# A change to a kernel

A Trainium2 kernel in Tile for eight cores. Each change is traced through the code before it is run; then its result is given, and at the end why.

## The inputs

From the reference program:

~~~python
kernel_name = 'mk_xattn_seq_d1_seqx_r2_fa052a'
~~~

The reference program's inputs, by name, type and shape, before any split over the cores:

~~~text
x: bfloat16 [16, 512, 640]
ctx_2048: bfloat16 [16, 512, 1024]
L0_xattn_to_q_w: bfloat16 [640, 640]
L0_xattn_to_k_w: bfloat16 [1024, 640]
L0_xattn_to_v_w: bfloat16 [1024, 640]
L0_xattn_to_k_object_w: bfloat16 [1024, 640]
L0_xattn_to_v_object_w: bfloat16 [1024, 640]
L0_xattn_to_k_others_w: bfloat16 [1024, 640]
L0_xattn_to_v_others_w: bfloat16 [1024, 640]
L0_xattn_to_k_ip_w: bfloat16 [1024, 640]
L0_xattn_to_v_ip_w: bfloat16 [1024, 640]
L0_xattn_to_out_w: bfloat16 [640, 640]
L0_xattn_to_out_b: bfloat16 [640]
~~~

## The kernel

This version passes the check below.

~~~python
from contextlib import ExitStack
import concourse.bass as bass
from concourse import mybir
from concourse.libnrt import (
    PhysicalAddress,
    get_dma_mask_from_physical,
    logical_to_physical_core_id,
)
from concourse.masks import make_identity
BF = mybir.dt.bfloat16
F32 = mybir.dt.float32
AF = mybir.ActivationFunctionType
ALU = mybir.AluOpType
AX = mybir.AxisListType
PFX = "L0_xattn_to_"
SCALE = 32.0 ** -0.5
GROUPS = [list(range(8))]
SEGS = [("txt", 0, 77), ("obj", 77, 81), ("oth", 81, 85), ("ip", 85, 512)]
WK = {"txt": PFX + "k_w", "obj": PFX + "k_object_w", "oth": PFX + "k_others_w", "ip": PFX + "k_ip_w"}
WV = {"txt": PFX + "v_w", "obj": PFX + "v_object_w", "oth": PFX + "v_others_w", "ip": PFX + "v_ip_w"}
def input_shard_spec():
    allc = ("core_a", "core_b", "hbm")
    return {"x": (allc, None, None), "ctx_2048": (allc, None, None)}
def send_to_rank0(tc, cc, sem, gather, src, slot_of, store):
    for arm in tc.SwitchCoreId([mybir.EngineType.Pool, mybir.EngineType.SP], n=256):
        rank = arm.logical % 8
        first = arm.logical - rank
        node = arm.node_id_4
        me = int(arm) % 128
        zero = logical_to_physical_core_id(first, node, trn_type="TRN2")
        if rank == 0:
            total = 0
            for r in range(1, 8):
                ps = logical_to_physical_core_id(first + r, node, trn_type="TRN2")
                total += bin(get_dma_mask_from_physical(ps, zero)).count("1")
            cc.wait_inc(sem, total, acquire=[gather])
            store()
        else:
            pa = PhysicalAddress.from_phys(zero, node_id=node)
            cc.remote_dma(
                slot_of(rank), src, remote_sem=sem, pid=pa.pnc, routing_id=pa.rid,
                dma_engine_mask=get_dma_mask_from_physical(me, zero),
            )
def plain_attention(tc, ins, emit_out):
    nc = tc.nc
    x, ctx = ins["x"], ins["ctx_2048"]
    with ExitStack() as st:
        cst = st.enter_context(tc.tile_pool(name="pl_c", bufs=1))
        wp = st.enter_context(tc.tile_pool(name="pl_w", bufs=2))
        io = st.enter_context(tc.tile_pool(name="pl_io", bufs=1))
        wk = st.enter_context(tc.tile_pool(name="pl_t", bufs=2))
        ps = st.enter_context(tc.tile_pool(name="pl_ps", bufs=2, space=bass.MemoryType.PSUM))
        ident = cst.tile([128, 128], BF, name="pl_ident")
        make_identity(nc, ident[:])
        wq = cst.tile([128, 5, 640], BF, name="pl_wq")
        nc.sync.dma_start(out=wq[:], in_=ins[PFX + "q_w"].rearrange("(k p) n -> p k n", p=128))
        wo = cst.tile([128, 5, 640], BF, name="pl_wo")
        nc.sync.dma_start(out=wo[:], in_=ins[PFX + "out_w"].rearrange("(k p) n -> p k n", p=128))
        bias = cst.tile([128, 640], BF, name="pl_bias")
        nc.sync.dma_start(out=bias[:], in_=ins[PFX + "out_b"][:].unsqueeze(0).to_broadcast([128, 640]))
        for b in range(2):
            xs = io.tile([128, 4, 640], BF, name="pl_xs")
            nc.sync.dma_start(out=xs[:], in_=x[b].rearrange("(t p) c -> p t c", p=128))
            cs = io.tile([128, 4, 1024], BF, name="pl_cs")
            nc.sync.dma_start(out=cs[:], in_=ctx[b].rearrange("(t p) c -> p t c", p=128))
            xT = io.tile([128, 5, 512], BF, name="pl_xT")
            cT = io.tile([128, 8, 512], BF, name="pl_cT")
            for dst, srct, n in ((xT, xs, 5), (cT, cs, 8)):
                for k in range(n):
                    for t in range(4):
                        pt = ps.tile([128, 128], BF, name="pl_tp")
                        nc.tensor.transpose(pt[:], srct[:, t, k * 128:(k + 1) * 128], ident[:])
                        nc.vector.tensor_copy(dst[:, k, t * 128:(t + 1) * 128], pt[:])
            QT = io.tile([128, 5, 512], BF, name="pl_QT")
            KT = io.tile([128, 5, 512], BF, name="pl_KT")
            for c in range(5):
                pq = ps.tile([128, 512], F32, name="pl_mm")
                for k in range(5):
                    nc.tensor.matmul(pq[:], wq[:, k, c * 128:(c + 1) * 128], xT[:, k, :], start=(k == 0), stop=(k == 4))
                nc.scalar.copy(QT[:, c, :], pq[:])
            V = io.tile([128, 4, 640], BF, name="pl_V")
            cTm = io.tile([128, 8, 4, 128], BF, name="pl_cTm")
            nc.vector.memset(cTm[:], 0.0)
            for si, (s, lo, hi) in enumerate(SEGS):
                h1 = min(hi, 128)
                nc.vector.tensor_copy(cTm[:, :, si, lo:h1], cT[:, :, lo:h1])
            for s, lo, hi in SEGS:
                w = wp.tile([128, 8, 640], BF, name="pl_wkv")
                nc.sync.dma_start(out=w[:], in_=ins[WK[s]].rearrange("(k p) n -> p k n", p=128))
                for c in range(5):
                    pk = ps.tile([128, 512], F32, name="pl_mm")
                    for k in range(8):
                        nc.tensor.matmul(pk[:, lo:hi], w[:, k, c * 128:(c + 1) * 128], cT[:, k, lo:hi], start=(k == 0), stop=(k == 7))
                    nc.scalar.copy(KT[:, c, lo:hi], pk[:, lo:hi])
            vacc = io.tile([128, 640], F32, name="pl_vacc")
            for si, (s, lo, hi) in enumerate(SEGS):
                w = wp.tile([128, 8, 640], BF, name="pl_wkv")
                nc.sync.dma_start(out=w[:], in_=ins[WV[s]].rearrange("(k p) n -> p k n", p=128))
                for t in range(4 if s == "ip" else 1):
                    for h0 in (0, 320):
                        pv = ps.tile([128, 512], F32, name="pl_mm")
                        for k in range(8):
                            lhs = cTm[:, k, si, :] if t == 0 else cT[:, k, t * 128:(t + 1) * 128]
                            nc.tensor.matmul(pv[:, :320], lhs, w[:, k, h0:h0 + 320], start=(k == 0), stop=(k == 7))
                        if t > 0:
                            nc.vector.tensor_copy(V[:, t, h0:h0 + 320], pv[:, :320])
                        elif si == 0:
                            nc.vector.tensor_copy(vacc[:, h0:h0 + 320], pv[:, :320])
                        elif si < 3:
                            nc.vector.tensor_tensor(vacc[:, h0:h0 + 320], pv[:, :320], vacc[:, h0:h0 + 320], ALU.add)
                        else:
                            nc.vector.tensor_tensor(V[:, 0, h0:h0 + 320], pv[:, :320], vacc[:, h0:h0 + 320], ALU.add)
            for qt in range(4):
                attn = wk.tile([128, 640], BF, name="pl_attn")
                for h in range(20):
                    g, r0 = h // 4, 32 * (h % 4)
                    s_ps = ps.tile([128, 512], F32, name="pl_mm")
                    nc.tensor.matmul(s_ps[:], QT[r0:r0 + 32, g, qt * 128:(qt + 1) * 128], KT[r0:r0 + 32, g, :], start=True, stop=True)
                    m = wk.tile([128, 4], F32, name="pl_m")
                    for si, (s, lo, hi) in enumerate(SEGS):
                        nc.vector.tensor_reduce(m[:, si:si + 1], s_ps[:, lo:hi], AX.X, ALU.max)
                    nm = wk.tile([128, 4], F32, name="pl_nm")
                    nc.vector.tensor_scalar(nm[:], m[:], -SCALE, None, ALU.mult)
                    l = wk.tile([128, 4], F32, name="pl_l")
                    p = wk.tile([128, 512], BF, name="pl_p")
                    for si, (s, lo, hi) in enumerate(SEGS):
                        nc.scalar.activation(p[:, lo:hi], s_ps[:, lo:hi], AF.Exp, bias=nm[:, si:si + 1], scale=SCALE, accum_out=l[:, si:si + 1])
                    rl = wk.tile([128, 4], F32, name="pl_rl")
                    nc.vector.reciprocal(rl[:], l[:])
                    pn = wk.tile([128, 512], BF, name="pl_pn")
                    for si, (s, lo, hi) in enumerate(SEGS):
                        nc.vector.tensor_scalar(pn[:, lo:hi], p[:, lo:hi], rl[:, si:si + 1], None, ALU.mult)
                    pt = ps.tile([128, 4, 128], BF, name="pl_tp")
                    for t in range(4):
                        nc.tensor.transpose(pt[:, t, :], pn[:, t * 128:(t + 1) * 128], ident[:])
                    pT = wk.tile([128, 4, 128], BF, name="pl_pT")
                    nc.vector.tensor_copy(pT[:], pt[:])
                    po = ps.tile([128, 32], F32, name="pl_po")
                    for t in range(4):
                        nc.tensor.matmul(po[:], pT[:, t, :], V[:, t, h * 32:(h + 1) * 32], start=(t == 0), stop=(t == 3))
                    nc.scalar.copy(attn[:, h * 32:(h + 1) * 32], po[:])
                pa = ps.tile([128, 5, 128], BF, name="pl_tp")
                for k in range(5):
                    nc.tensor.transpose(pa[:, k, :], attn[:, k * 128:(k + 1) * 128], ident[:])
                aT = wk.tile([128, 5, 128], BF, name="pl_aT")
                nc.vector.tensor_copy(aT[:], pa[:])
                ob = wk.tile([128, 640], BF, name="pl_ob", bufs=3)
                xb = wk.tile([128, 640], F32, name="pl_xb")
                nc.vector.tensor_tensor(xb[:], xs[:, qt, :], bias[:], ALU.add)
                for h0 in (0, 320):
                    pj = ps.tile([128, 512], F32, name="pl_mm")
                    for k in range(5):
                        nc.tensor.matmul(pj[:, :320], aT[:, k, :], wo[:, k, h0:h0 + 320], start=(k == 0), stop=(k == 4))
                    nc.vector.tensor_tensor(ob[:, h0:h0 + 320], pj[:, :320], xb[:, h0:h0 + 320], ALU.add)
                emit_out(b, qt, ob)
Q_W, OUT_W, OUT_B = PFX + "q_w", PFX + "out_w", PFX + "out_b"
KSEG = ["txt", "obj", "oth"]
def fast_attention(tc, ins, emit_out):
    nc = tc.nc
    x, ctx = ins["x"], ins["ctx_2048"]
    st = ExitStack()
    cst = st.enter_context(tc.tile_pool(name="c", bufs=1))
    big = st.enter_context(tc.tile_pool(name="big", bufs=6))
    r_p = st.enter_context(tc.tile_pool(name="r", bufs=78))
    t_p = st.enter_context(tc.tile_pool(name="t", bufs=3))
    o_p = st.enter_context(tc.tile_pool(name="o", bufs=2))
    s_ps = st.enter_context(tc.tile_pool(name="sps", bufs=5, space=bass.MemoryType.PSUM))
    m_ps = st.enter_context(tc.tile_pool(name="mps", bufs=3, space=bass.MemoryType.PSUM))
    def row():
        return r_p.tile([128, 512], BF, name="R")
    def big_tile(shape=(128, 8, 640)):
        return big.tile(list(shape), BF, name="big")
    rl_all = cst.tile([128, 8, 20, 4], F32, name="rl_all")
    xn = [cst.tile([128, 4, 640], BF, name=f"xn{b}") for b in range(2)]
    wq = cst.tile([128, 5, 640], BF, name="wq")
    bias = cst.tile([128, 640], BF, name="bias")
    def load_x(eng, b):
        for h in range(2):
            eng.dma_start(out=xn[b][:, 2 * h:2 * h + 2], in_=x[b, 256 * h:256 * h + 256].rearrange("(t p) c -> p t c", p=128))
    def load_ctx(eng, dst, b):
        v = ctx[b].rearrange("(qb qi) (cb r) -> cb qi qb r", qi=32, cb=4)
        for cb in range(4):
            eng.dma_start(out=dst[32 * cb:32 * cb + 32], in_=v[cb])
    def load_w(eng, name):
        w = big_tile()
        v = ins[name].rearrange("(cb t ci) n -> cb ci t n", cb=4, t=8)
        for cb in range(4):
            eng.dma_start(out=w[32 * cb:32 * cb + 32], in_=v[cb])
        return w
    load_x(nc.sync, 0)
    nc.scalar.dma_start(out=wq[:], in_=ins[Q_W].rearrange("(t p) n -> p t n", p=128))
    cs = [big_tile((128, 16, 256)), None]
    load_ctx(nc.sync, cs[0], 0)
    wkip = load_w(nc.sync, WK["ip"])
    wvip = load_w(nc.sync, WV["ip"])
    cs[1] = big_tile((128, 16, 256))
    load_ctx(nc.sync, cs[1], 1)
    load_x(nc.sync, 1)
    wk = {s: load_w(nc.sync, WK[s]) for s in KSEG}
    wv = {s: load_w(nc.sync, WV[s]) for s in KSEG}
    wo = big_tile((128, 5, 640))
    nc.sync.dma_start(out=wo[:], in_=ins[OUT_W].rearrange("(t p) n -> p t n", p=128))
    nc.sync.dma_start(out=bias[:], in_=ins[OUT_B][:].unsqueeze(0).to_broadcast([128, 640]))
    ident = cst.tile([128, 128], BF, name="ident")
    make_identity(nc, ident[:])
    rem = cst.tile([128, 8, 86], BF, name="rem")
    txt = cst.tile([128, 8, 154], BF, name="txt")
    sml = cst.tile([128, 8, 96], BF, name="sml")
    oo = cst.tile([128, 8, 16], BF, name="oo")
    vip = [cst.tile([128, 3, 20, 33], BF, name=f"vip{b}") for b in range(2)]
    vmix = [cst.tile([128, 4, 20, 33], BF, name=f"vmix{b}") for b in range(2)]
    srem = cst.tile([128, 20, 33], BF, name="srem")
    stxt = cst.tile([128, 20, 33], BF, name="stxt")
    ssml = cst.tile([128, 20, 33], BF, name="ssml")
    nc.gpsimd.memset(sml[:], 0.0)
    cT = [[], []]
    for b in range(2):
        for t in range(8):
            c = row()
            nc.vector.transpose(c[:].rearrange("p (a c) -> p a c", c=32), cs[b][:, :, t * 32:(t + 1) * 32])
            cT[b].append(c)
            nc.gpsimd.tensor_copy(txt[:, t, b * 77:(b + 1) * 77], c[:, 0:77])
            nc.gpsimd.tensor_copy(oo[:, t, :].rearrange("p (s b n) -> p s b n", s=2, b=2)[:, :, b, :], c[:, 77:85].rearrange("p (s n) -> p s n", s=2))
            nc.gpsimd.tensor_copy(rem[:, t, b * 43:(b + 1) * 43], c[:, 469:512])
    nc.gpsimd.tensor_copy(sml[:, :, 0:26], txt[:, :, 128:154])
    nc.gpsimd.tensor_copy(sml[:, :, 32:40], oo[:, :, 0:8])
    nc.gpsimd.tensor_copy(sml[:, :, 64:72], oo[:, :, 8:16])
    for v in vmix:
        nc.gpsimd.memset(v[:], 0.0)
    for v in vip:
        nc.gpsimd.memset(v[:, :, :, 32:33], 1.0)
    for v in (srem, stxt, ssml):
        nc.gpsimd.memset(v[:, :, 32:33], 1.0)
    xT, QT, KT = {}, {}, {}
    def evac(eng, out, in_):
        (eng.copy if eng is nc.scalar else eng.tensor_copy)(out, in_)
    def x_transpose(b, k, eng):
        ps = m_ps.tile([128, 512], BF, name="mm")
        for t in range(4):
            nc.tensor.transpose(ps[:, t * 128:(t + 1) * 128], xn[b][:, t, k * 128:(k + 1) * 128], ident[:])
        xT[b, k] = row()
        evac(eng, xT[b, k][:], ps[:])
    def q_proj(b, ct, eng):
        ps = m_ps.tile([128, 512], F32, name="mm")
        for k in range(5):
            nc.tensor.matmul(ps[:], wq[:, k, ct * 128:(ct + 1) * 128], xT[b, k][:], start=(k == 0), stop=(k == 4))
        QT[b, ct] = row()
        evac(eng, QT[b, ct][:], ps[:])
    def k_tile(b, ct):
        if (b, ct) not in KT:
            KT[b, ct] = row()
        return KT[b, ct]
    def k_ip(b, ct, eng):
        ps = m_ps.tile([128, 512], F32, name="mm")
        for k in range(8):
            nc.tensor.matmul(ps[:, :427], wkip[:, k, ct * 128:(ct + 1) * 128], cT[b][k][:, 85:512], start=(k == 0), stop=(k == 7))
        evac(eng, k_tile(b, ct)[:, :427], ps[:, :427])
    def k_small(ct):
        ps = m_ps.tile([128, 512], F32, name="mm")
        v = ps[:, :170].rearrange("p (b n) -> p b n", b=2)
        for s, lo, n, src in (("txt", 0, 77, txt[:, :, :]), ("obj", 77, 4, oo[:, :, 0:8]), ("oth", 81, 4, oo[:, :, 8:16])):
            for k in range(8):
                nc.tensor.matmul(v[:, :, lo:lo + n], wk[s][:, k, ct * 128:(ct + 1) * 128], src[:, k, :].rearrange("p (b n) -> p b n", b=2), start=(k == 0), stop=(k == 7))
        for b in range(2):
            nc.vector.tensor_copy(k_tile(b, ct)[:, 427:512], v[:, b, :])
    def v_block(lhs, w, m, dst, h0):
        ps = m_ps.tile([128, 512], F32, name="mm")
        for k in range(8):
            nc.tensor.matmul(ps[:m, :320], lhs(k), w[:, k, h0:h0 + 320], start=(k == 0), stop=(k == 7))
        nc.vector.tensor_copy(dst[:m, h0 // 32:h0 // 32 + 10, 0:32], ps[:m, :320].rearrange("p (h d) -> p h d", d=32))
    def v_small(h0):
        ps = m_ps.tile([128, 512], F32, name="mm")
        for k in range(8):
            for j, s in enumerate(KSEG):
                nc.tensor.matmul(ps[32 * j:32 * j + 32, :320], sml[:, k, 32 * j:32 * j + 32], wv[s][:, k, h0:h0 + 320], start=(k == 0), stop=(k == 7), tile_position=(0, 32 * j))
        nc.vector.tensor_copy(ssml[:96, h0 // 32:h0 // 32 + 10, 0:32], ps[:96, :320].rearrange("p (h d) -> p h d", d=32))
    def v_moves():
        for b in range(2):
            nc.sync.dma_start(out=vmix[b][0:43, 0], in_=srem[b * 43:(b + 1) * 43])
        nc.sync.dma_start(out=vmix[0][43:120, 1], in_=stxt[0:77])
        nc.sync.dma_start(out=vmix[1][43:94, 1], in_=stxt[77:128])
        nc.sync.dma_start(out=vmix[1][94:120, 1], in_=ssml[0:26])
        for b in range(2):
            nc.sync.dma_start(out=vmix[b][120:124, 2], in_=ssml[32 + 4 * b:36 + 4 * b])
            nc.sync.dma_start(out=vmix[b][124:128, 3], in_=ssml[64 + 4 * b:68 + 4 * b])
    P = {}
    def burst(b, qh, g, pair):
        tiles = [s_ps.tile([128, 2, 256], F32, name="s") for _ in range(4)]
        qs = slice(qh * 256, qh * 256 + 256)
        for i in range(2):
            kt = 2 * pair + i
            for j in range(4):
                r = slice(32 * j, 32 * j + 32)
                nc.tensor.matmul(tiles[j][:, i, :], KT[b, g][r, kt * 128:(kt + 1) * 128], QT[b, g][r, qs], start=True, stop=True)
        for j in range(4):
            p = row()
            nc.scalar.activation(p[:].rearrange("p (a c) -> p a c", a=2), tiles[j][:], AF.Exp, scale=SCALE)
            P[b, qh, g, pair, j] = p
    attn = {}
    def pv(b, g, qt):
        if g == 0:
            attn[b, qt] = o_p.tile([128, 640], BF, name="attn", bufs=4)
        t = t_p.tile([128, 4, 4, 32], BF, name="t")
        n = b * 4 + qt
        qh, q0 = qt // 2, (qt % 2) * 128
        for u in range(2):
            ps = m_ps.tile([128, 512], F32, name="mm")
            o = ps[:, :264].rearrange("p (h s d) -> p h s d", h=2, s=4)
            for i in range(2):
                j = 2 * u + i
                h = 4 * g + j
                def lhs(kt):
                    a = (kt % 2) * 256 + q0
                    return P[b, qh, g, kt // 2, j][:, a:a + 128]
                nc.tensor.matmul(o[:, i], lhs(3), vmix[b][:, :, h, :], start=True, stop=False)
                for kt in range(3):
                    nc.tensor.matmul(o[:, i, 0, :], lhs(kt), vip[b][:, kt, h, :], start=False, stop=(kt == 2))
            rl = rl_all[:, n, 4 * g + 2 * u:4 * g + 2 * u + 2, :]
            nc.vector.reciprocal(rl, o[:, :, :, 32])
            nc.vector.tensor_tensor(t[:, 2 * u:2 * u + 2], o[:, :, :, 0:32], rl.unsqueeze(3).to_broadcast([128, 2, 4, 32]), ALU.mult)
        t2 = t_p.tile([128, 4, 2, 32], BF, name="t2")
        nc.vector.tensor_tensor(t2[:], t[:, :, 0:2, :], t[:, :, 2:4, :], ALU.add)
        nc.vector.tensor_tensor(attn[b, qt][:, g * 128:(g + 1) * 128].rearrange("p (h d) -> p h d", d=32), t2[:, :, 0, :], t2[:, :, 1, :], ALU.add)
    def out_proj(b, qt):
        xb = o_p.tile([128, 640], F32, name="xb")
        nc.gpsimd.tensor_tensor(xb[:], xn[b][:, qt, :], bias[:], ALU.add)
        pt = m_ps.tile([128, 5, 128], BF, name="mm")
        for k in range(5):
            nc.tensor.transpose(pt[:, k, :], attn[b, qt][:, k * 128:(k + 1) * 128], ident[:])
        aT = o_p.tile([128, 5, 128], BF, name="aT")
        nc.vector.tensor_copy(aT[:], pt[:])
        ob = o_p.tile([128, 640], BF, name="ob", bufs=3)
        for h0 in (0, 320):
            ps = m_ps.tile([128, 512], F32, name="mm")
            for k in range(5):
                nc.tensor.matmul(ps[:, :320], aT[:, k, :], wo[:, k, h0:h0 + 320], start=(k == 0), stop=(k == 4))
            nc.vector.tensor_tensor(ob[:, h0:h0 + 320], ps[:, :320], xb[:, h0:h0 + 320], ALU.add)
        emit_out(b, qt, ob)
    bursts = [(0, 0, g, 0) for g in range(5)] + [(0, 0, g, 1) for g in range(5)]
    bursts += [(b, qh, g, pair) for b, qh in ((0, 1), (1, 0), (1, 1)) for g in range(5) for pair in range(2)]
    items = []
    def add(cost, first, last, fn, *a):
        items.append((cost, first, last, fn, a))
    def vip_items(b):
        for t in range(3):
            for h0 in (0, 320):
                add(1.32, 0, 99, v_block, lambda k, t=t: cT[b][k][:, 85 + t * 128:213 + t * 128], wvip, 128, vip[b][:, t], h0)
    for ct in range(1, 5):
        add(1.8, 0, ct, k_ip, 0, ct, nc.vector)
    vip_items(0)
    for ct in range(5):
        add(1.8, 0, 20 + 2 * ct, k_ip, 1, ct, nc.vector)
    for ct in range(5):
        add(1.1, 3, 5 + ct, k_small, ct)
    vip_items(1)
    for h0 in (0, 320):
        add(1.32, 0, 99, v_block, lambda k: rem[:, k, :], wvip, 86, srem, h0)
    for h0 in (0, 320):
        add(1.32, 0, 99, v_block, lambda k: txt[:, k, 0:128], wv["txt"], 128, stxt, h0)
    for h0 in (0, 320):
        add(1.4, 0, 99, v_small, h0)
    add(0, 0, 99, v_moves)
    for b in range(2):
        for qh in range(2):
            for g in range(5):
                last = bursts.index((b, qh, g, 1))
                for qt in (2 * qh, 2 * qh + 1):
                    add(.58, last + 1, 99, pv, b, g, qt)
                    if g == 4:
                        add(2.0, last + 1, 99, out_proj, b, qt)
            if b == 0 and qh == 0:
                for k in range(5):
                    add(.35, 0, 20, x_transpose, 1, k, nc.vector)
                for ct in range(5):
                    add(1.35, 0, 20 + 2 * ct, q_proj, 1, ct, nc.vector)
    with tc.manual_schedule(engines={mybir.EngineType.PE}):
        for k in range(5):
            x_transpose(0, k, nc.scalar)
        for ct in range(5):
            q_proj(0, ct, nc.scalar)
        k_ip(0, 0, nc.scalar)
        left = list(items)
        total = sum(i[0] for i in left) - 8
        done = 0.0
        for n, bu in enumerate(bursts):
            rest = []
            for it in left:
                if it[2] <= n:
                    it[3](*it[4])
                    done += it[0]
                else:
                    rest.append(it)
            left = rest
            burst(*bu)
            goal = total * (n + 1) / 40 + min(n + 1, 39 - n, 10) * 1.0
            while left and done + left[0][0] / 2 <= goal:
                pick = next((i for i, it in enumerate(left) if it[1] <= n), None)
                if pick is None:
                    break
                it = left.pop(pick)
                it[3](*it[4])
                done += it[0]
        for it in left:
            it[3](*it[4])
    return rl_all, st
def kernel(tc, ins, outs):
    nc = tc.nc
    out = outs[0].rearrange("b s c -> (b s) c")
    gather = nc.dram_tensor("gather", [8, 8, 128, 640], BF)
    with tc.collective(replica_groups=GROUPS, shared_outs=[gather[:]], sems=8) as cc:
        cc.wait_entry_barrier(synchronizes=[gather[:]])
        def emit_out(b, qt, ob):
            n = b * 4 + qt
            nc.sync.dma_start(out=out[n * 128:(n + 1) * 128, :], in_=ob[:])
            send_to_rank0(tc, cc, cc.sems[n], gather[:, n], ob[:], lambda r: gather[r, n],
                          lambda: nc.sync.dma_start(
                              out=out.rearrange("(r n p) c -> r n p c", r=8, n=8)[1:8, n], in_=gather[1:8, n]))
        rl_all, st = fast_attention(tc, ins, emit_out)
        st.close()
~~~

## The check

Each version is built for the chip and then run in the instruction-level simulator with its race detector on. The run must end, and the outputs must be finite and agree with the reference within bounds. A version can fail by a data race, a semaphore race, a deadlock, NaN or inf, wrong values, a read of memory that it has not written, or a refusal by the build. The simulator fills memory that was never written with NaN and refuses most reads of bytes that still belong to an earlier tile. Tile gives a tile its slot at its first write; tiles of one tag take their slots in the order in which the code first writes them, while other ready work may be reordered; a deadlock over slots is found when the kernel is built.

## Change 1, to the kernel above

~~~diff
--- before.py
+++ after.py
@@ -161,7 +161,7 @@
     st = ExitStack()
     cst = st.enter_context(tc.tile_pool(name="c", bufs=1))
     big = st.enter_context(tc.tile_pool(name="big", bufs=6))
-    r_p = st.enter_context(tc.tile_pool(name="r", bufs=78))
+    r_p = st.enter_context(tc.tile_pool(name="r", bufs=79))
     t_p = st.enter_context(tc.tile_pool(name="t", bufs=3))
     o_p = st.enter_context(tc.tile_pool(name="o", bufs=2))
     s_ps = st.enter_context(tc.tile_pool(name="sps", bufs=5, space=bass.MemoryType.PSUM))
@@ -188,16 +188,16 @@
             eng.dma_start(out=w[32 * cb:32 * cb + 32], in_=v[cb])
         return w
     load_x(nc.sync, 0)
-    nc.scalar.dma_start(out=wq[:], in_=ins[Q_W].rearrange("(t p) n -> p t n", p=128))
+    nc.sync.dma_start(out=wq[:], in_=ins[Q_W].rearrange("(t p) n -> p t n", p=128))
     cs = [big_tile((128, 16, 256)), None]
     load_ctx(nc.sync, cs[0], 0)
     wkip = load_w(nc.sync, WK["ip"])
     wvip = load_w(nc.sync, WV["ip"])
     cs[1] = big_tile((128, 16, 256))
     load_ctx(nc.sync, cs[1], 1)
-    load_x(nc.sync, 1)
     wk = {s: load_w(nc.sync, WK[s]) for s in KSEG}
     wv = {s: load_w(nc.sync, WV[s]) for s in KSEG}
+    load_x(nc.sync, 1)
     wo = big_tile((128, 5, 640))
     nc.sync.dma_start(out=wo[:], in_=ins[OUT_W].rearrange("(t p) n -> p t n", p=128))
     nc.sync.dma_start(out=bias[:], in_=ins[OUT_B][:].unsqueeze(0).to_broadcast([128, 640]))
@@ -213,8 +213,14 @@
     stxt = cst.tile([128, 20, 33], BF, name="stxt")
     ssml = cst.tile([128, 20, 33], BF, name="ssml")
     nc.gpsimd.memset(sml[:], 0.0)
+    for v in vmix:
+        nc.gpsimd.memset(v[:], 0.0)
+    for v in vip:
+        nc.gpsimd.memset(v[:, :, :, 32:33], 1.0)
+    for v in (srem, stxt, ssml):
+        nc.gpsimd.memset(v[:, :, 32:33], 1.0)
     cT = [[], []]
-    for b in range(2):
+    def ctx_transpose(b):
         for t in range(8):
             c = row()
             nc.vector.transpose(c[:].rearrange("p (a c) -> p a c", c=32), cs[b][:, :, t * 32:(t + 1) * 32])
@@ -222,15 +228,10 @@
             nc.gpsimd.tensor_copy(txt[:, t, b * 77:(b + 1) * 77], c[:, 0:77])
             nc.gpsimd.tensor_copy(oo[:, t, :].rearrange("p (s b n) -> p s b n", s=2, b=2)[:, :, b, :], c[:, 77:85].rearrange("p (s n) -> p s n", s=2))
             nc.gpsimd.tensor_copy(rem[:, t, b * 43:(b + 1) * 43], c[:, 469:512])
-    nc.gpsimd.tensor_copy(sml[:, :, 0:26], txt[:, :, 128:154])
-    nc.gpsimd.tensor_copy(sml[:, :, 32:40], oo[:, :, 0:8])
-    nc.gpsimd.tensor_copy(sml[:, :, 64:72], oo[:, :, 8:16])
-    for v in vmix:
-        nc.gpsimd.memset(v[:], 0.0)
-    for v in vip:
-        nc.gpsimd.memset(v[:, :, :, 32:33], 1.0)
-    for v in (srem, stxt, ssml):
-        nc.gpsimd.memset(v[:, :, 32:33], 1.0)
+        if b == 1:
+            nc.gpsimd.tensor_copy(sml[:, :, 0:26], txt[:, :, 128:154])
+            nc.gpsimd.tensor_copy(sml[:, :, 32:40], oo[:, :, 0:8])
+            nc.gpsimd.tensor_copy(sml[:, :, 64:72], oo[:, :, 8:16])
     xT, QT, KT = {}, {}, {}
     def evac(eng, out, in_):
         (eng.copy if eng is nc.scalar else eng.tensor_copy)(out, in_)
@@ -255,14 +256,25 @@
         for k in range(8):
             nc.tensor.matmul(ps[:, :427], wkip[:, k, ct * 128:(ct + 1) * 128], cT[b][k][:, 85:512], start=(k == 0), stop=(k == 7))
         evac(eng, k_tile(b, ct)[:, :427], ps[:, :427])
-    def k_small(ct):
-        ps = m_ps.tile([128, 512], F32, name="mm")
-        v = ps[:, :170].rearrange("p (b n) -> p b n", b=2)
-        for s, lo, n, src in (("txt", 0, 77, txt[:, :, :]), ("obj", 77, 4, oo[:, :, 0:8]), ("oth", 81, 4, oo[:, :, 8:16])):
+    koo = cst.tile([128, 2, 5, 2, 4], BF, name="koo")
+    def k_txt(ct):
+        ps = m_ps.tile([128, 512], F32, name="mm")
+        v = ps[:, :154].rearrange("p (b n) -> p b n", b=2)
+        for k in range(8):
+            nc.tensor.matmul(ps[:, :154], wk["txt"][:, k, ct * 128:(ct + 1) * 128], txt[:, k, :], start=(k == 0), stop=(k == 7))
+        for b in range(2):
+            nc.vector.tensor_copy(k_tile(b, ct)[:, 427:504], v[:, b, :])
+    def k_oo(si):
+        s = KSEG[1 + si]
+        ps = m_ps.tile([128, 512], F32, name="mm")
+        for ct in range(5):
             for k in range(8):
-                nc.tensor.matmul(v[:, :, lo:lo + n], wk[s][:, k, ct * 128:(ct + 1) * 128], src[:, k, :].rearrange("p (b n) -> p b n", b=2), start=(k == 0), stop=(k == 7))
-        for b in range(2):
-            nc.vector.tensor_copy(k_tile(b, ct)[:, 427:512], v[:, b, :])
+                nc.tensor.matmul(ps[:, ct * 8:ct * 8 + 8], wk[s][:, k, ct * 128:(ct + 1) * 128], oo[:, k, si * 8:si * 8 + 8], start=(k == 0), stop=(k == 7))
+        nc.vector.tensor_copy(koo[:, si].rearrange("p c b n -> p (c b n)"), ps[:, :40])
+        if si == 1:
+            for b in range(2):
+                for ct in range(5):
+                    nc.gpsimd.tensor_copy(k_tile(b, ct)[:, 504:512].rearrange("p (s n) -> p s n", s=2), koo[:, :, ct, b, :])
     def v_block(lhs, w, m, dst, h0):
         ps = m_ps.tile([128, 512], F32, name="mm")
         for k in range(8):
@@ -297,111 +309,140 @@
             nc.scalar.activation(p[:].rearrange("p (a c) -> p a c", a=2), tiles[j][:], AF.Exp, scale=SCALE)
             P[b, qh, g, pair, j] = p
     attn = {}
-    def pv(b, g, qt):
-        if g == 0:
+    def pv_unit(b, g, qt, u, t):
+        n = b * 4 + qt
+        qh, q0 = qt // 2, (qt % 2) * 128
+        ps = m_ps.tile([128, 512], F32, name="mm")
+        o = ps[:, :264].rearrange("p (h s d) -> p h s d", h=2, s=4)
+        for i in range(2):
+            j = 2 * u + i
+            h = 4 * g + j
+            def lhs(kt):
+                a = (kt % 2) * 256 + q0
+                return P[b, qh, g, kt // 2, j][:, a:a + 128]
+            nc.tensor.matmul(o[:, i], lhs(3), vmix[b][:, :, h, :], start=True, stop=False)
+            for kt in range(3):
+                nc.tensor.matmul(o[:, i, 0, :], lhs(kt), vip[b][:, kt, h, :], start=False, stop=(kt == 2))
+        rl = rl_all[:, n, 4 * g + 2 * u:4 * g + 2 * u + 2, :]
+        nc.vector.reciprocal(rl, o[:, :, :, 32])
+        nc.vector.tensor_tensor(t[:, 2 * u:2 * u + 2], o[:, :, :, 0:32], rl.unsqueeze(3).to_broadcast([128, 2, 4, 32]), ALU.mult)
+    def pv(b, g, qt, eng=None):
+        if (b, qt) not in attn:
             attn[b, qt] = o_p.tile([128, 640], BF, name="attn", bufs=4)
         t = t_p.tile([128, 4, 4, 32], BF, name="t")
-        n = b * 4 + qt
-        qh, q0 = qt // 2, (qt % 2) * 128
         for u in range(2):
-            ps = m_ps.tile([128, 512], F32, name="mm")
-            o = ps[:, :264].rearrange("p (h s d) -> p h s d", h=2, s=4)
-            for i in range(2):
-                j = 2 * u + i
-                h = 4 * g + j
-                def lhs(kt):
-                    a = (kt % 2) * 256 + q0
-                    return P[b, qh, g, kt // 2, j][:, a:a + 128]
-                nc.tensor.matmul(o[:, i], lhs(3), vmix[b][:, :, h, :], start=True, stop=False)
-                for kt in range(3):
-                    nc.tensor.matmul(o[:, i, 0, :], lhs(kt), vip[b][:, kt, h, :], start=False, stop=(kt == 2))
-            rl = rl_all[:, n, 4 * g + 2 * u:4 * g + 2 * u + 2, :]
-            nc.vector.reciprocal(rl, o[:, :, :, 32])
-            nc.vector.tensor_tensor(t[:, 2 * u:2 * u + 2], o[:, :, :, 0:32], rl.unsqueeze(3).to_broadcast([128, 2, 4, 32]), ALU.mult)
+            pv_unit(b, g, qt, u, t)
         t2 = t_p.tile([128, 4, 2, 32], BF, name="t2")
-        nc.vector.tensor_tensor(t2[:], t[:, :, 0:2, :], t[:, :, 2:4, :], ALU.add)
-        nc.vector.tensor_tensor(attn[b, qt][:, g * 128:(g + 1) * 128].rearrange("p (h d) -> p h d", d=32), t2[:, :, 0, :], t2[:, :, 1, :], ALU.add)
-    def out_proj(b, qt):
-        xb = o_p.tile([128, 640], F32, name="xb")
-        nc.gpsimd.tensor_tensor(xb[:], xn[b][:, qt, :], bias[:], ALU.add)
+        eng = eng or nc.gpsimd
+        eng.tensor_tensor(t2[:], t[:, :, 0:2, :], t[:, :, 2:4, :], ALU.add)
+        eng.tensor_tensor(attn[b, qt][:, g * 128:(g + 1) * 128].rearrange("p (h d) -> p h d", d=32), t2[:, :, 0, :], t2[:, :, 1, :], ALU.add)
+    aT, xb = {}, {}
+    def out_t(b, qt, ks):
         pt = m_ps.tile([128, 5, 128], BF, name="mm")
-        for k in range(5):
-            nc.tensor.transpose(pt[:, k, :], attn[b, qt][:, k * 128:(k + 1) * 128], ident[:])
-        aT = o_p.tile([128, 5, 128], BF, name="aT")
-        nc.vector.tensor_copy(aT[:], pt[:])
-        ob = o_p.tile([128, 640], BF, name="ob", bufs=3)
+        if (b, qt) not in aT:
+            aT[b, qt] = o_p.tile([128, 5, 128], BF, name="aT")
+            xb[b, qt] = o_p.tile([128, 640], F32, name="xb")
+            nc.gpsimd.tensor_tensor(xb[b, qt][:], xn[b][:, qt, :], bias[:], ALU.add)
+        for i, k in enumerate(ks):
+            nc.tensor.transpose(pt[:, i, :], attn[b, qt][:, k * 128:(k + 1) * 128], ident[:])
+        nc.vector.tensor_copy(aT[b, qt][:, ks[0]:ks[-1] + 1, :], pt[:, :len(ks), :])
+    ob, ops = {}, {}
+    def out_m(b, qt, ks, pool=None):
         for h0 in (0, 320):
-            ps = m_ps.tile([128, 512], F32, name="mm")
-            for k in range(5):
-                nc.tensor.matmul(ps[:, :320], aT[:, k, :], wo[:, k, h0:h0 + 320], start=(k == 0), stop=(k == 4))
-            nc.vector.tensor_tensor(ob[:, h0:h0 + 320], ps[:, :320], xb[:, h0:h0 + 320], ALU.add)
-        emit_out(b, qt, ob)
-    bursts = [(0, 0, g, 0) for g in range(5)] + [(0, 0, g, 1) for g in range(5)]
-    bursts += [(b, qh, g, pair) for b, qh in ((0, 1), (1, 0), (1, 1)) for g in range(5) for pair in range(2)]
-    items = []
-    def add(cost, first, last, fn, *a):
-        items.append((cost, first, last, fn, a))
-    def vip_items(b):
-        for t in range(3):
-            for h0 in (0, 320):
-                add(1.32, 0, 99, v_block, lambda k, t=t: cT[b][k][:, 85 + t * 128:213 + t * 128], wvip, 128, vip[b][:, t], h0)
-    for ct in range(1, 5):
-        add(1.8, 0, ct, k_ip, 0, ct, nc.vector)
-    vip_items(0)
-    for ct in range(5):
-        add(1.8, 0, 20 + 2 * ct, k_ip, 1, ct, nc.vector)
-    for ct in range(5):
-        add(1.1, 3, 5 + ct, k_small, ct)
-    vip_items(1)
-    for h0 in (0, 320):
-        add(1.32, 0, 99, v_block, lambda k: rem[:, k, :], wvip, 86, srem, h0)
-    for h0 in (0, 320):
-        add(1.32, 0, 99, v_block, lambda k: txt[:, k, 0:128], wv["txt"], 128, stxt, h0)
-    for h0 in (0, 320):
-        add(1.4, 0, 99, v_small, h0)
-    add(0, 0, 99, v_moves)
-    for b in range(2):
-        for qh in range(2):
-            for g in range(5):
-                last = bursts.index((b, qh, g, 1))
-                for qt in (2 * qh, 2 * qh + 1):
-                    add(.58, last + 1, 99, pv, b, g, qt)
-                    if g == 4:
-                        add(2.0, last + 1, 99, out_proj, b, qt)
-            if b == 0 and qh == 0:
-                for k in range(5):
-                    add(.35, 0, 20, x_transpose, 1, k, nc.vector)
-                for ct in range(5):
-                    add(1.35, 0, 20 + 2 * ct, q_proj, 1, ct, nc.vector)
-    with tc.manual_schedule(engines={mybir.EngineType.PE}):
+            if ks[0] == 0:
+                ops[h0] = (pool or m_ps).tile([128, 512], F32, name="s" if pool else "mm")
+            ps = ops[h0]
+            for k in ks:
+                nc.tensor.matmul(ps[:, :320], aT[b, qt][:, k, :], wo[:, k, h0:h0 + 320], start=(k == 0), stop=(k == 4))
+            if ks[-1] == 4:
+                if h0 == 0:
+                    ob[b, qt] = o_p.tile([128, 640], BF, name="ob", bufs=3)
+                nc.vector.tensor_tensor(ob[b, qt][:, h0:h0 + 320], ps[:, :320], xb[b, qt][:, h0:h0 + 320], ALU.add)
+        if ks[-1] == 4:
+            emit_out(b, qt, ob[b, qt])
+    A0 = [(0, 0, g, 0) for g in range(5)]
+    A1 = [(0, 1, g, 0) for g in range(5)]
+    later = [(0, qh, g, 1) for qh in range(2) for g in range(5)]
+    later += [(1, qh, g, pair) for qh in range(2) for g in range(5) for pair in range(2)]
+    def vb(b, t, h0):
+        v_block(lambda k: cT[b][k][:, 85 + t * 128:213 + t * 128], wvip, 128, vip[b][:, t], h0)
+    halves = (0, 320)
+    with tc.manual_schedule(engines={mybir.EngineType.PE, mybir.EngineType.DVE}):
+        ctx_transpose(0)
         for k in range(5):
             x_transpose(0, k, nc.scalar)
         for ct in range(5):
             q_proj(0, ct, nc.scalar)
-        k_ip(0, 0, nc.scalar)
-        left = list(items)
-        total = sum(i[0] for i in left) - 8
+        for ct in range(5):
+            k_ip(0, ct, nc.scalar if ct == 0 else nc.vector)
+            if ct > 0:
+                burst(*A0[ct - 1])
+        ctx_transpose(1)
+        vl = [(0, t, h0) for t in range(3) for h0 in halves]
+        vb(*vl[0])
+        burst(*A0[4])
+        for i in range(5):
+            vb(*vl[i + 1])
+            burst(*A1[i])
+        for ct in range(5):
+            k_txt(ct)
+        for ct in range(2):
+            k_ip(1, ct, nc.vector)
+        k_oo(0)
+        for ct in range(2, 4):
+            k_ip(1, ct, nc.vector)
+        k_oo(1)
+        k_ip(1, 4, nc.vector)
+        burst(*later[0])
+        for h0 in halves:
+            v_block(lambda k: rem[:, k, :], wvip, 86, srem, h0)
+        burst(*later[1])
+        for h0 in halves:
+            v_block(lambda k: txt[:, k, 0:128], wv["txt"], 128, stxt, h0)
+        burst(*later[2])
+        for h0 in halves:
+            v_small(h0)
+        v_moves()
+        burst(*later[3])
+        vb(1, 0, 0)
+        later = later[4:]
+        jobs = [(1.32, 99, vb, 1, t, h0) for t in range(3) for h0 in halves][1:]
+        jobs += [(.35, later.index((1, 0, 0, 0)), x_transpose, 1, k, nc.vector) for k in range(5)]
+        jobs += [(1.35, later.index((1, 0, ct, 0)), q_proj, 1, ct, nc.vector) for ct in range(5)]
+        items = []
+        for b in range(2):
+            for qh in range(2):
+                a, c = 2 * qh, 2 * qh + 1
+                seq = [(g, a) for g in range(5)] + [(g, c) for g in range(5)] if (b, qh) == (1, 1) else [(g, qt) for g in range(5) for qt in (a, c)]
+                for g, qt in seq:
+                    first = later.index((b, qh, g, 1)) + 1 if (b, qh, g, 1) in later else 0
+                    items.append((.58, first, 99, pv, b, g, qt))
+                    if jobs:
+                        items.append((jobs[0][0], 0) + tuple(jobs[0][1:]))
+                        jobs.pop(0)
+                    if g == 4:
+                        items.append((.35, first, 99, out_t, b, qt, range(5)))
+                        items.append((1.65, first + 1, 99, out_m, b, qt, range(5)))
+        total = sum(i[0] for i in items) - 10
+        left = items
         done = 0.0
-        for n, bu in enumerate(bursts):
-            rest = []
-            for it in left:
-                if it[2] <= n:
-                    it[3](*it[4])
-                    done += it[0]
-                else:
-                    rest.append(it)
-            left = rest
+        for n, bu in enumerate(later):
+            due = [it for it in left if it[2] <= n]
+            left = [it for it in left if it[2] > n]
+            for it in due:
+                it[3](*it[4:])
+                done += it[0]
             burst(*bu)
-            goal = total * (n + 1) / 40 + min(n + 1, 39 - n, 10) * 1.0
+            goal = total * (n + 1) / len(later)
             while left and done + left[0][0] / 2 <= goal:
                 pick = next((i for i, it in enumerate(left) if it[1] <= n), None)
                 if pick is None:
                     break
                 it = left.pop(pick)
-                it[3](*it[4])
+                it[3](*it[4:])
                 done += it[0]
         for it in left:
-            it[3](*it[4])
+            it[3](*it[4:])
     return rl_all, st
 def kernel(tc, ins, outs):
     nc = tc.nc
~~~

### Trace

1. Hunks in order.
 - a. Pool `r`: `bufs=78` becomes `bufs=79`, tag `R`, 1,024 bytes a slot.
 - b. The `wq` load moves to the sync queue; `load_x(nc.sync, 1)` moves behind the `wk`/`wv` loads (tag `big`, 6 slots).
 - c. The `vmix`, `vip`, `srem`, `stxt`, `ssml` memsets move up; the context transposes become `ctx_transpose(b)`, with the `sml` copies under `b == 1`.
 - d. `k_small` becomes `k_txt` and `k_oo`, with a new tile `koo` [128,2,5,2,4] BF.
 - e. `pv` is split into `pv_unit` and `pv`; its last adds go to gpsimd. `out_proj` becomes `out_t` and `out_m` (tags `aT`, `xb`, `ob`, `mm`).
 - f. The order of bursts and items is rewritten, and DVE joins PE in `manual_schedule`. Tags `s` (5 slots), `mm` (3 slots) and `R` are touched.

2. Space, in bytes per partition.
 - Pool `c`: 2,560 + 10,240 + 6,400 + 1,280 + 256 + 1,376 + 2,464 + 1,536 + 256 + 7,920 + 10,560 + 3,960 + 160 = 48,968.
 - `big`: 6 × 10,240 = 61,440. `r`: 79 × 1,024 = 80,896. `t`: 3 × 1,536 = 4,608. `o`: 5,120 + 5,120 + 2,560 + 3,840 = 16,640.
 - The sum is 212,552. Rounding each tile up to 32 bytes adds 88, giving 212,640.
 - The Trainium skill (SBUF) gives about 208 KiB usable, which is 212,992. It fits by a small margin, with the word "about" as the remaining doubt. PSUM stays at 5 + 3 banks.

3. `big` slots. The first six are `cs[0]`, `wkip`, `wvip`, `cs[1]`, `wk` txt and `wk` obj. Does `wk` oth starve? `ctx_transpose(0)` reads `cs[0]` first and frees its slot. `wv` txt follows on `cs[1]`. The last readers of `wk` txt, `wk` obj, `wkip` and `wk` oth lie in `k_txt`, `k_oo` and `k_ip(1, 4)`, all before `v_small` needs `wv` obj and oth. `xn[1]` is first read by the `x_transpose(1, k)` jobs, after those loads. No cycle here.

4. Memsets and copies. `sml` is zeroed first and its three copies follow the `b == 1` loop, so `txt` columns 128:154 and all of `oo` are written. The `vmix` memset precedes `v_moves` in code order. This closes.

5. `k_oo`. `oo[:, k, si*8:si*8+8]` holds (b n), so PSUM column ct*8 + b*4 + n agrees with `"p c b n -> p (c b n)"`, 40 columns. Does each `start` in the shared bank harm earlier groups? The groups run one after another. The Trainium skill (PSUM) says that `first_mm` clears bits and not data, so finished columns survive.
 `koo` slice 0 is written in `k_oo(0)` and slice 1 in `k_oo(1)`, before the gpsimd copies, which touch only SBUF. The target 504:512 splits into obj 504:508 and oth 508:512, matching the old columns 427 + 77 and 427 + 81. This closes.

6. Early bursts. `A0` and `A1` have pair 0, so they read `KT` columns 0:256, written by `k_ip(0, ct)` as 0:427. `burst(*A0[ct - 1])` comes after `k_ip(0, ct - 1)`. `later[0]` = (0,0,0,1) reads 256:512, after `k_txt` and `k_oo(1)`. Written data is present.

7. `R` slots, by first writes in code order up to the fourth `later` burst.
 - `cT[0]` 8, `xT[0]` 5, `QT[0]` 5, `KT[0]` 5.
 - `A0[0..3]` 16, `cT[1]` 8, `A0[4]` 4, `A1` 20.
 - `KT[1]` 5, first written by `k_txt`.
 - `later[0..3]` 16.
 The total is 92. The tiles whose last reader is behind this point are `xT[0]` (5, after `q_proj(0, ..)`) and `cT[0]` (8, after `vb(0, 2, 320)`). Live: 92 − 13 = 79, exactly the pool. So far every exp gets a slot.

8. Next, `vb(1, 0, 0)` reads `cT[1]` but five more `vb(1, ..)` jobs remain, so it frees nothing. Then `later = later[4:]` leaves 26 bursts: index 0 is (0,0,4,1), 1 to 5 are (0,1,g,1), and 6 is (1,0,0,0). In trip n = 0, `due` takes items with `it[2] <= 0`; the smallest limit is 6, so it is empty. `burst(*bu)` runs before any `pv`, and its four `p = row()` tiles would be live rows 80 to 83.
 Can any of the 79 be free? `QT[0]` and `KT[0]` are read by later[1..5], `KT[1]` by batch 1, `cT[1]` by the `vb` jobs, and all 56 `P` rows await `pv`. None is free.

9. Is the wait relieved by work after the burst? PE only writes PSUM in the burst, so it can move on while ACT waits for rows. Total cost: `pv` 40 × 0.58 = 23.2, jobs 6.6 + 1.75 + 6.75 = 15.1, output 8 × 2.0 = 16; 54.3 − 10 = 44.3. The goal at n = 0 is 44.3 / 26 = 1.70.
 - `pv(0, 0, 0)`: 0 + 0.29 fits; done 0.58.
 - `vb(1, 0, 320)`: 0.58 + 0.66 = 1.24 fits; done 1.90.
 - `pv(0, 0, 1)`: 1.90 + 0.29 = 2.19 exceeds 1.70, so the loop stops.
 Each `P` row covers 256 queries, by `a = (kt % 2) * 256 + q0`, with q0 0 for qt 0 and 128 for qt 1. So `pv(0, 0, 0)` alone frees no row; `pv(0, 0, 1)` is the second reader, and it is emitted after burst n = 1.

10. Burst n = 1 in the `s` pool. Burst n = 0 holds four of five slots, each released only by its exp, which lacks an `R` slot. Burst n = 1 writes `tiles[0]` into the fifth slot; its matmul into `tiles[1]` needs a sixth. PE stops there.
 `manual_schedule(engines={PE, DVE})` holds PE to the written order, so `pv(0, 0, 1)` cannot pass. The cycle: burst 1 matmul ← `s` slot ← exp of burst 0 ← `R` slot ← `pv(0, 0, 1)` ← burst 1 matmul. At least three free rows would be needed to get past it, so a miscount by one or two does not rescue it.

11. Remaining places. `out_t` precedes `out_m` in the list, with at most two `aT`/`xb` alive. Jobs keep `x_transpose` before `q_proj`, and all 15 are placed among the 20 batch-0 `pv` items. The gpsimd adds read only SBUF tiles `t` and `t2`. No fault there.

12. Weighing. The tight space total closes, and the data reads close. The slot cycle of steps 7 to 10 holds for every schedule, since PE order is fixed and `R` tiles take slots in code order. The forecast is a deadlock over slots, met at the second burst of the 26-burst loop and found at build.

Verdict before the run: it deadlocks (chance of passing: 7 in 100).

### Result

The version deadlocked.

~~~text
concourse.bass_interp.DeadlockException: Deadlock detected!
Tile xb_2692 (needed by I-2693, InstTensorTensor from kernel.py::345) is waiting for a slot of tag 'xb' (without tag= or offset=, a tile's tag is its name) of pool 'o' (bufs=2); all of that tag's slots are held by xb_1616, xb_2005.
Tile R_1089 (needed by I-1090, InstActivation from kernel.py::309) is waiting for a slot of tag 'R' (without tag= or offset=, a tile's tag is its name) of pool 'r' (bufs=79); all of that tag's slots are held by R_1059, R_1061, R_1063, R_1065, R_290, R_298, R_306, R_314, R_322, R_333, R_344, R_358, R_360, R_362, R_364, R_375, R_389, R_391, R_393, R_395, R_406, R_420, R_422, R_424, R_426, R_437, R_451, R_453, R_455, R_457, R_459, R_464, R_469, R_474, R_479, R_484, R_489, R_494, R_524, R_526, R_528, R_530, R_554, R_556, R_558, R_560, R_584, R_586, R_588, R_590, R_614, R_616, R_618, R_620, R_644,  [cut]
Tile s_1135 (needed by I-1139, InstMatmult from kernel.py::306) is waiting for a slot of tag 's' (without tag= or offset=, a tile's tag is its name) of pool 'sps' (bufs=5); all of that tag's slots are held by s_1077, s_1078, s_1079, s_1080, s_1134.
If the tiles on a line above must be live at the same time, raise bufs= for their tag or give some of them another tag.
Core 0, ins I-1092, InstActivation from kernel.py::309 deadlocked waiting for instruction I-1090, InstActivation from kernel.py::309 to start in instruction I-1092
Core 0, ins I-1094, InstActivation from kernel.py::309 deadlocked waiting for instruction I-1092, InstActivation from kernel.py::309 to start in instruction I-1094
Core 0, ins I-1140, InstMatmult from kernel.py::306 deadlocked waiting for instruction I-1139, InstMatmult from kernel.py::306 to start in instruction I-1140
Core 0, ins I-1141, InstMatmult from kernel.py::306 deadlocked waiting for instruction I-1140, InstMatmult from kernel.py::306 to start in instruction I-1141
[cut]
~~~

## Trying a fix

Steps 9 and 10 already found this cycle: R_1089 is the first exp row of burst n = 0; s_1077 to s_1080 are its tiles, s_1134 and s_1135 begin the next burst. xb_2692 merely queues behind unreached out_m calls. Restoring a lead in goal places pv(0, 0, 1) earlier.

~~~diff
--- before.py
+++ after.py
@@ -434,5 +434,5 @@
                 done += it[0]
             burst(*bu)
-            goal = total * (n + 1) / len(later)
+            goal = total * (n + 1) / len(later) + 10
             while left and done + left[0][0] / 2 <= goal:
                 pick = next((i for i, it in enumerate(left) if it[1] <= n), None)
~~~

After burst 0 the goal is 11.70, so eight pv calls precede burst 1. Live rows would reach 83 against 79, but PE passes burst 0 in four s slots and the pv calls free rows before any x_transpose row. Recounted later peaks stay below 79, also at batch 1. At most two aT and xb tiles live. Space is unchanged; its small margin and the Pool order around the sends remain the risks. Chance of passing: 84 in 100.

The patched version passed the check.

The run confirms that a goal raised by 10 removes this deadlock in the check; the patched version was not run on a chip. It does not confirm the recounted rows, such as 83. The patch cures the fault and adds no wait: it emits `pv`, jobs and output work earlier, which gives up the even spread of that work over the 26 bursts.

## Why change 1 failed

The rule that decides is stated under "The check": a tile takes its slot at its first write, and tiles of one tag are first written in code order. `manual_schedule` adds a fixed order on PE and DVE, so a reader written behind a blocked matmul cannot pass it to free a slot.

Before the change the goal carried the lead `min(n + 1, 39 - n, 10) * 1.0`, and no burst stood before the paced loop, where fourteen now do. There `pv` could first be picked after the burst of index 6, the seventh, and the items ahead of it in the list could put it later. The peak of that version is not computed here.

On a chip. The build stops while the instructions are being ordered, so no program exists and nothing reaches a chip.

The trace in hindsight. The forecast was right, by the real cause. Steps 7 to 10 decided it, and their counts hold.

One detail is loose. Step 11 says "The gpsimd adds read only SBUF tiles `t` and `t2`". That holds for the two adds in `pv`; the gpsimd add in `out_t` reads `xn` and `bias`. Both are in SBUF, so nothing follows from it.

The space total of 212,640 recounts. The patched version keeps the same pools and passed, so that doubt is settled for the build.

To carry over. When a reordering emits producers before a paced loop, count the live tiles of the shared tag at loop entry against `bufs`. Then check that the last reader that frees a slot is not queued behind work that needs one, on an engine kept in written order.
